# A change to a kernel

A Trainium2 kernel in raw Bass. Each change is traced through the code before it is run; then its result is given, and at the end why.

## The kernel

This version passes the check below. Parts that the changes do not touch are left out, as marked.

~~~python
from contextlib import ExitStack
import numpy as np
import concourse.bass as bass
from concourse import mybir
F32 = mybir.dt.float32
BF16 = mybir.dt.bfloat16
I32 = mybir.dt.int32
U32 = mybir.dt.uint32
ALU = mybir.AluOpType
ACT = mybir.ActivationFunctionType
AX_X = mybir.AxisListType.X
PAD, BOS, EOS, ROW, SEP = 10, 11, 12, 13, 14
# ... lines 13 to 15 left out
RSQRT_MAGIC = 1597463007.0
BELOW_ALL = -3.0e38
def tower_kernel(nc, x, token_table, pos_table, row_table, col_table, w_spatial, tok_gamma, tok_beta,
                 W_q, W_k, W_v, W_o, attn_gamma, attn_beta, g1, g2, W1, b1, W2, b2, out):
    B, T = x.shape
    D = token_table.shape[1]
# ... lines 22 to 25 left out
    H = 8
    HD = D // H
    HG = 32
    G = g1.shape[1]
    E = g2.shape[2]
    NE = G * E
    NR = 1 + G
    FF = W1.shape[3]
    FC = FF // 128
    P = 128
    N = B * T
    CH = 4
    NCH = B // CH
# ... lines 39 to 43 left out
    W_BUFS = 4
# ... lines 45 to 49 left out
    with ExitStack() as ctx:
        def sb(name, shape, dt=F32):
            return ctx.enter_context(nc.sbuf_tensor(name, shape, dt))
# ... lines 53 to 56 left out
        def area(name, words):
            whole = sb(name, [P, words])
            used = [0]
            def take(shape, dt=F32):
                n = int(np.prod(shape[1:])) * mybir.dt.size(dt) // 4
                lo = used[0]
                used[0] += n
                assert used[0] <= words, (name, used[0])
                v = whole[0:shape[0], lo:lo + n]
                if dt != F32:
                    v = v.bitcast(dt)
                dims = " ".join(f"d{i}" for i in range(len(shape) - 1))
                return v.rearrange(f"p ({dims}) -> p {dims}", **{f"d{i}": d for i, d in enumerate(shape[1:-1])})
            def again():
                used[0] = 0
            return take, again
        ident = sb("ident", [P, P])
# ... lines 74 to 78 left out
        head_mask = sb("head_mask", [P, H])
        descending = sb("descending", [P, E])
        region_start = sb("region_start", [P, NE])
        destination = sb("destination", [P, B, PICKS], I32)
        lane = sb("lane", [P, 1])
        w_T = sb("w_T", [P, 5, P])
# ... lines 85 to 89 left out
        g12 = sb("g12", [P, NR * E])
        b2_sb = sb("b2_sb", [NE, D])
        EW = FF + FC + FC * D
        experts = sb("experts", [P, NE, EW])
# ... lines 94 to 99 stand in the diff
        var = sb("var", [P, B])
        rstd = sb("rstd", [P, B])
        nt_y = sb("nt_y", [P, B])
# ... lines 103 to 109 stand in the diff
        b1_raw = take([NE, FF])
        table = take([96, D])
        ids = take([96, T], I32)
# ... lines 113 to 115 left out
        codes = take([96, T], BF16)
        codes_by_seq = take([96, B, T], BF16)
        onehot = take([96, B, T])
# ... lines 119 to 135 stand in the diff
        xT_t = take([P, 2, P])
        hT_t = take([P, 2, FC, P])
        y_t = take([P, RING, D])
# ... lines 139 to 146 left out
        tab_e = take([1, P], I32)
        tab_r = take([1, P], I32)
        pad_at = take([1, NE], I32)
        y_in = experts[:].rearrange("p e w -> p (e w)")[:, 0:N * PICKS].rearrange("p (c n) -> p c n", c=NCH)
# ... lines 151 to 157 stand in the diff
        rest = sb("rest", [P, CH * NR, E])
        oh = [sb(f"oh{i}", [P, CH * NR, E]) for i in range(2)]
        top = [sb(f"top{i}", [P, CH * NR]) for i in range(2)]
        topi = sb("topi", [P, CH * NR])
        w_pair = [sb(f"w_pair{i}", [P, CH * NR]) for i in range(2)]
# ... lines 163 to 165 left out
        slot = sb("slot", [P, CH, NE])
        slot_oh = sb("slot_oh", [P, CH, NE])
        slot_sum = sb("slot_sum", [P, NE])
        per_group = sb("per_group", [P, CH, 4, G])
# ... lines 170 to 175 left out
        S = [psum("S0"), psum("S1")]
        PT = [psum("PT0"), psum("PT1")]
        M0, M1, M2, M3 = psum("M0"), psum("M1"), psum("M2"), psum("M3")
# ... lines 179 to 181 left out
        def s(name):
            if name not in names:
                names[name] = sem(name)
            return names[name]
        def at(t, b):
            return t[:, b] if isinstance(b, int) else t[:, bass.ds(b, 1)].squeeze(1)
        def some(t, b, n):
            return t[:, b:b + n] if isinstance(b, int) else t[:, bass.ds(b, n)]
        def ge(eng, name, n):
            if not (isinstance(n, int) and n <= 0):
                eng.wait_ge(s(name), n)
# ... lines 193 to 196 left out
        class Steps:
            def __init__(self, eng, name, per):
                self.eng, self.sem, self.per, self.k, self.round = eng, s(name), per, 0, 0
            def start(self, r):
                assert self.k in (0, self.per), (self.k, self.per)
                self.k, self.round = 0, r
            def did(self, ins):
                ins.then_inc(self.sem, 1)
                self.k += 1
            def ready(self):
                self.eng.wait_ge(self.sem, self.round * self.per + self.k)
            def then(self, ins):
                self.did(ins)
                self.ready()
        W_SP, W_Q, W_K, W_V, W_O = range(5)
# ... lines 212 to 215 left out
        def _(sp):
            sp.wait_ge(s("ids_zero"), 1)
            for k in range(3):
                sp.dma_start(ids[32 * k:32 * k + B, :], x).then_inc(s("ids_in"), 16)
# ... lines 220 to 224 left out
            for t_, v_ in ((gam_t, tok_gamma), (bet_t, tok_beta), (gam_a, attn_gamma), (bet_a, attn_beta)):
                sp.dma_start(t_[:], across(v_)).then_inc(s("pos_in"), 16)
            sp.wait_ge(s("table_zero"), 1)
            sp.dma_start(table[0:VOCAB, :], token_table).then_inc(s("table_in"), 16)
            sp.dma_start(g12[:, 0:G], g1).then_inc(s("g_in"), 16)
            for g in range(G):
                sp.dma_start(g12[:, G + g * E:G + (g + 1) * E], g2[g]).then_inc(s("g_in"), 16)
# ... lines 232 to 279 left out
        def _(pool):
            nc.gpsimd.memset(ids[:], 0).then_inc(s("ids_zero"), 1)
            nc.gpsimd.memset(table[:], 0.0).then_inc(s("table_zero"), 1)
            nc.gpsimd.memset(ident[:], 0.0).then_inc(s("pool_set"), 1)
            nc.gpsimd.memset(ones[:], 1.0).then_inc(s("pool_set"), 1)
            nc.gpsimd.memset(pick_seq[:], 0.0).then_inc(s("pool_set"), 1)
            nc.gpsimd.memset(head_mask[:], 1.0).then_inc(s("pool_set"), 1)
# ... lines 287 to 308 left out
            nc.gpsimd.affine_select(out=head_mask[:], in_=head_mask[:], compare_op=ALU.is_ge, fill=0.0, base=0,
                                    pattern=[[-HD, H]], channel_multiplier=1).then_inc(s("head_set"), 1)
            pool.wait_ge(s("head_set"), 1)
            nc.gpsimd.affine_select(out=head_mask[:], in_=head_mask[:], compare_op=ALU.is_ge, fill=0.0, base=HD - 1,
                                    pattern=[[HD, H]], channel_multiplier=-1).then_inc(s("head_mask_ready"), 1)
# ... lines 314 to 326 left out
            nc.gpsimd.memset(payload[:], 0.0).then_inc(s("router_consts"), 1)
            nc.gpsimd.memset(pad_rows[:], 0.0).then_inc(s("pad_zero"), 1)
            pool.wait_ge(s("pad_zero"), 1)
# ... lines 330 to 345 stand in the diff
                pool.reg_mov(out_tiles[k], 1)
            with pool.Fori(0, NT // RING) as it:
                for r in range(RING):
# ... lines 349 to 355 left out
        def _(pe):
            pe.wait_ge(s("ident_ready"), 1)
            pe.wait_ge(s("w_in"), 16 * 7)
            for i in range(4):
                nc.tensor.transpose(M0[:, 128 * i:128 * i + 128], w_raw[:, i, :], ident[:]).then_inc(s("wT"), 1)
            nc.tensor.transpose(M1[:, 0:128], w_raw[:, 4, :], ident[:]).then_inc(s("wT"), 1)
            nc.tensor.transpose(M2[:, 0:MAX_H], rc_raw[:, :], ident[0:MAX_H, 0:MAX_H]).then_inc(s("wT"), 1)
            pe.wait_ge(s("rcT_ready"), 2)
            pe.wait_ge(s("w_T"), 1)
# ... lines 365 to 377 left out
            pe.wait_ge(s("w_T"), 5)
# ... lines 379 to 383 left out
                                     start=True, stop=True).then_inc(s("embedded"), 1)
            def x_transpose(b, j):
                pe.wait_ge(s("xa"), b + 1)
# ... lines 387 to 405 stand in the diff
                    pe.wait_ge(s("probs"), 2 * b + k + 1)
                    ge(pe, f"probsT{k}", b)
                    for i in range(4):
                        ins = nc.tensor.transpose(PT[k][:, 128 * i:128 * i + 128], probs[:, j % 2, 4 * k + i, :],
                                                  ident[:])
                    ins.then_inc(s(f"probsT_ps{k}"), 1)
            def context(b, j):
                pe.wait_ge(s("v_heads"), b + 1)
# ... lines 414 to 416 left out
                for h in range(H):
                    q = HG * (h % 4)
                    ins = nc.tensor.matmul(M3[q:q + HG, 128 * (h // 4):128 * (h // 4) + 128],
                                           v_heads[:, j % 2, h, :], probsT[:, h, :], start=True, stop=True)
                ins.then_inc(s("cT_ps"), 1)
            def context_back(b, j):
                pe.wait_ge(s("cT_heads"), b + 1)
                for k in range(2):
                    ins = nc.tensor.transpose(M3[:, 256 + 128 * k:384 + 128 * k], cT_heads[:, k, :], ident[:])
                ins.then_inc(s("c_ps"), 1)
            def out_proj(b, j):
# ... lines 428 to 446 stand in the diff
                ge(pe, "picked_all", c)
                for q in range(CH):
                    o = M2[:, NE * q:NE * (q + 1)]
                    nc.tensor.matmul(o, ones[:], picked_before[:], start=True, stop=False)
                    for q2 in range(q):
# ... lines 452 to 460 stand in the diff
                    if not (last and j + 2 >= CH):
# ... lines 462 to 479 stand in the diff
            x_transpose(1, 1)
            qkv(1, 1)
            chunk(0)
# ... lines 483 to 488 stand in the diff
            nc.tensor.matmul(M2[:, 448:512], ones[:], picked_before[:], start=True, stop=True
                             ).then_inc(s("counts_ps"), 1)
            pe.wait_ge(s("tile_tab"), 2)
# ... lines 492 to 494 left out
            def tile_in(it, r):
                pe.wait_ge(s(f"tile_loaded{r}"), it * 16 + 16)
                nc.tensor.transpose(x_bank[r % 2][:, 0:128], x_t[:, r, 0:D], ident[:]).then_inc(s("xT_t_ps"), 1)
# ... lines 498 to 504 left out
            def tile_down(it, r):
# ... lines 506 to 508 left out
                for k in range(FC):
                    pe.wait_ge(s(f"hT{k}"), it * RING + r + 1)
                    ins = nc.tensor.matmul(y_bank[r % 2][:, 0:128], hT_t[:, r % 2, k, :], w2[:, k, :],
                                           start=(k == 0), stop=(k == FC - 1))
                ins.then_inc(s("y_ps"), 1)
# ... lines 514 to 519 left out
            def tiles(it, last):
                lo = slice(it * RING, it * RING + RING) if isinstance(it, int) else bass.ds(it * RING, RING)
                pe.load(regs, tab_e[0:1, lo])
                for r in range(RING):
                    ahead(tile_in, it, r + 2, last)
# ... lines 525 to 530 stand in the diff
                    ins = nc.tensor.transpose(S[0][0:NE, 128 * q:128 * q + 128], combine[:, c * CH + q, :], ident[:])
                ins.then_inc(s("combT_ps"), 1)
                pe.wait_ge(s("combT"), c + 1)
                ge(pe, "bias_added", c)
                for q in range(CH):
                    ins = nc.tensor.matmul(S[1][:, 128 * q:128 * q + 128], combT[:, 128 * q:128 * q + 128], b2_sb[:],
                                           start=True, stop=True)
                ins.then_inc(s("bias_ps"), 1)
            pe.wait_ge(s("bias_added"), NCH)
            pe.wait_ge(s("table_ready"), 3)
            pe.wait_ge(s("experts_in"), 16 * 2 * G)
# ... lines 542 to 549 left out
        def _(act):
            act.wait_ge(s("wT"), 5)
            for i in range(5):
                src = M0[:, 128 * i:128 * i + 128] if i < 4 else M1[:, 0:128]
                nc.scalar.activation(w_T[:, i, :], src, ACT.Copy, scale=HD ** -0.5 if i == W_Q else 1.0
                                     ).then_inc(s("w_T"), 1)
# ... lines 556 to 574 stand in the diff
                    act.wait_ge(s(f"probsT_ps{k}"), b + 1)
                    ge(act, "cT_ps", b)
                    nc.scalar.copy(probsT[:, 4 * k:4 * k + 4, :].rearrange("p h t -> p (h t)"), PT[k][:, :]
                                   ).then_inc(s(f"probsT{k}"), 1)
            def context_copy(b, j):
                act.wait_ge(s("cT_ps"), b + 1)
                ge(act, "c_ps", b)
                nc.scalar.copy(cT_heads[:, :, :].rearrange("p k t -> p (k t)"), M3[:, 0:256]
# ... lines 583 to 635 stand in the diff
            for r in range(RING):
                row = act.snap(regs[r], min_val=0, max_val=NE * REGION - P)
                act.dma_start(x_rows[bass.ds(row, P), :], pad_rows[:]).then_inc(s("padded_third"), 16)
            for c in range(NCH):
                act.wait_ge(s("combT_ps"), c + 1)
                ge(act, "bias_ps", c)
                nc.scalar.copy(combT[:], S[0][0:NE, 0:512]).then_inc(s("combT"), 1)
            act.wait_ge(s("experts_in"), 16 * 2 * G)
# ... lines 644 to 651 left out
            def relu(it, r):
                act.wait_ge(s("w1_now"), it * RING + r + 1)
                act.wait_ge(s("h_ps0"), it * RING + r + 1)
                nc.scalar.activation(hT_t[:, r % 2, 0, :], h_bank[0][r % 2][:, 0:128], ACT.Relu,
                                     bias=w_now[:, r % W_BUFS, FF:FF + 1]).then_inc(s("hT0"), 1)
# ... lines 657 to 659 left out
            def tiles(it, last):
# ... lines 661 to 680 left out
            act.wait_ge(s("stored"), 16 * NCH)
        @block.vector
        def _(dve):
            V = nc.vector
            newton = Steps(dve, "newton_steps", 10)
            moments = Steps(dve, "moments_steps", 6)
            def mean_var(rnd, n, mean_, lo=0):
                even, odd = stats[:, lo:lo + n, 0:3], stats[:, lo:lo + n, 3:6]
                a_, b_, s_, v_ = nt_a[:, 0:n], nt_b[:, 0:n], nt_s[:, 0:n], var[:, 0:n]
                moments.start(rnd)
                moments.did(V.tensor_tensor(a_, even[:, :, 1], odd[:, :, 1], ALU.add))
                moments.did(V.tensor_tensor(b_, even[:, :, 1], odd[:, :, 1], ALU.subtract))
                moments.then(V.scalar_tensor_tensor(s_, even[:, :, 2], D * LN_EPS, odd[:, :, 2], ALU.add, ALU.add))
# ... lines 694 to 704 stand in the diff
            tk = Steps(dve, "token_steps", 24)
            tk.start(0)
# ... lines 707 to 721 left out
            V.tensor_copy(rc_T[0:HALF, 32:32 + MAX_H], M2[0:HALF, 0:MAX_H]).then_inc(s("rcT_ready"), 1)
            V.tensor_copy(rc_T[HALF:D, 64:64 + MAX_W], M2[HALF:D, 0:MAX_W]).then_inc(s("rcT_ready"), 1)
# ... lines 724 to 731 left out
            for k, most in ((1, MAX_H - 1), (2, MAX_W - 1)):
                part = slice(32 * k, 32 * k + 32)
                V.tensor_tensor(fl[k][part, :], run[k][part, 0:T], grid[part, :], ALU.mult).then_inc(s("emit"), 1)
# ... lines 735 to 748 left out
            V.tensor_copy(table[32:64, :], M2[32:64, 0:D]).then_inc(s("table_full"), 1)
            V.tensor_copy(table[64:96, :], M2[64:96, 0:D]).then_inc(s("table_full"), 1)
            dve.wait_ge(s("b1T_ps"), FC)
            for k in range(FC):
                V.tensor_copy(experts[:, :, FF + k], M3[:, 128 * k:128 * k + NE]).then_inc(s("b1T"), 1)
# ... lines 754 to 762 left out
            for c in range(NCH):
                dve.wait_ge(s("embedded"), c * CH + CH)
                V.tensor_tensor(h[:, c * CH:(c + 1) * CH, :], emb_bank[c][:, :].rearrange("p (a d) -> p a d", a=CH),
                                wide_d(pos, CH), ALU.add).then_inc(s("emb_done"), 1)
# ... lines 767 to 769 left out
            dve.wait_ge(s("emb_stats"), B)
# ... lines 771 to 773 left out
            for q in range(B):
                ins = V.tensor_scalar(h[:, q, :], h[:, q, :], mean[:, q:q + 1], rstd[:, q:q + 1], ALU.subtract,
# ... lines 776 to 778 left out
            V.tensor_tensor(h[:], h[:], wide_d(bet_t, B), ALU.add).then_inc(s("h0_here"), 1)
            dve.wait_ge(s("h0_here"), 1)
            for q in range(B):
                ins = V.bn_stats(stats[:, q, :], h[:, q, :])
            ins.then_inc(s("h0_stats"), 1)
# ... lines 784 to 812 stand in the diff
                dve.wait_ge(s("o_ps"), b + 1)
                V.tensor_tensor(y[:, j, :], M3[:, 0:128], xa[:, j, :], ALU.add).then_inc(s("y"), 1)
            def residual_stats(b, j):
# ... lines 816 to 847 stand in the diff
            def best(src, one_hot, value):
                route.then(V.tensor_reduce(value[:], src[:], AX_X, ALU.max))
                route.then(V.tensor_tensor(rt_a[:], src[:], wide(value[:]), ALU.is_ge))
# ... lines 851 to 854 left out
            def experts_of(t):
                return t[:].rearrange("p (a r) e -> p a r e", r=NR)[:, :, 1:NR, :]
            def groups_of(t):
                return t[:].rearrange("p (a r) e -> p a r e", r=NR)[:, :, 0, :]
            def by_tile(t):
                return t.rearrange("p a (g e) -> p a g e", e=E)
            def times(dst, experts, groups):
                for q in range(CH):
                    ins = V.tensor_tensor(dst[:, q], experts[:, q], groups[:, q].unsqueeze(2).broadcast_to([P, G, E]),
                                          ALU.mult)
                return ins
            def take_logits(c):
                dve.wait_ge(s("logits_ps"), c + 1)
                V.tensor_copy(logits[:].rearrange("p r e -> p (r e)"), M2[:, 0:RG * E]).then_inc(s("logits"), 1)
            def first_picks(c):
                dve.wait_ge(s("router_consts"), 9)
                dve.wait_ge(s("logits"), c + 1)
                route.start(c)
                best(logits, oh[0], top[0])
                route.then(V.scalar_tensor_tensor(rest[:], oh[0][:], BELOW_ALL, logits[:], ALU.mult, ALU.add))
            def second_picks(c):
                best(rest, oh[1], top[1])
# ... lines 877 to 907 stand in the diff
                    place.then(V.tensor_reduce(pick_vals[:, :, k, :], pg_prod[:], AX_X, ALU.add))
                ge(dve, "dispatched", c * (16 * CH * PICKS))
                for k in range(2):
                    V.tensor_tensor(payload[:, :, 2 * k:2 * k + 2, D + 1], pick_vals[:, :, k, 2:4],
                                    w_pair[k][:].rearrange("p (a r) -> p a r", r=NR)[:, :, 0:1].broadcast_to(
                                        [P, CH, 2]), ALU.mult).then_inc(s("payload_ready"), 1)
                V.tensor_copy(pick_row[:].rearrange("p a (k i) -> p a k i", k=2), pick_vals[:, :, :, 0:2]
                              ).then_inc(s("payload_ready"), 1)
                V.tensor_copy(payload[:, :, :, D:D + 1].bitcast(I32).squeeze(3), some(destination, c * CH, CH)
                              ).then_inc(s("payload_ready"), 1)
                V.tensor_reduce(slot_sum[:], picked[:].rearrange("p a e -> p e a"), AX_X, ALU.add
                                ).then_inc(s("picked_red"), 1)
                dve.wait_ge(s("picked_red"), c + 1)
# ... lines 921 to 927 stand in the diff
                for j in range(CH):
                    b = c * CH + j
# ... lines 930 to 973 stand in the diff
            counts = picked_n[:]
            tt.then(V.tensor_copy(counts, M2[:, 448:512]))
            tt.then(V.tensor_scalar(tile_cnt_i[:], counts, float(P - 1), None, ALU.add))
# ... lines 977 to 991 left out
            V.tensor_scalar(tile_tab[:, 0:1], tile_tab[:, 0:1], float(NE - 1), None, ALU.min
                            ).then_inc(s("tile_tab"), 1)
# ... lines 994 to 999 stand in the diff
                V.tensor_tensor(h[:, c * CH:(c + 1) * CH, :], h[:, c * CH:(c + 1) * CH, :],
                                S[1][:, :].rearrange("p (a d) -> p a d", a=CH), ALU.add).then_inc(s("bias_added"), 1)
# ... lines 1002 to 1004 left out
            def relu(it, r):
                dve.wait_ge(s("h_ps1"), it * RING + r + 1)
                V.tensor_scalar(hT_t[:, r % 2, 1, :], h_bank[1][r % 2][:, 0:128],
                                w_now[:, r % W_BUFS, FF + 1:FF + 2], 0.0, ALU.add, ALU.max).then_inc(s("hT1"), 1)
# ... lines 1009 to 1018 left out
            def tiles(it, last):
# ... lines 1020 to 1032 left out
            for c in range(NCH):
# ... lines 1034 to 1037 left out
                for j in range(PICKS):
                    ins = V.tensor_tensor(hc, hc, picks[:, :, j, :], ALU.add)
                    if j < PICKS - 1:
                        fin.then(ins)
                ins.then_inc(s("summed"), 1)
# ... lines 1043 to 1063 left out
~~~

## The check

Each version is built for the chip and then run in the instruction-level simulator with its race detector on. The run must end, and the outputs must be finite and agree with the reference within bounds. A version can fail by a data race, a semaphore race, a deadlock, NaN or inf, wrong values, a read of memory that it has not written, or a refusal by the build. The simulator fills memory that was never written with NaN and refuses most reads of bytes that still belong to an earlier tile.

## Change 1, to the kernel above

~~~diff
--- before.py
+++ after.py
@@ -94,6 +94,7 @@
         h = sb("h", [P, B, D])
         xa_mean = sb("xa_mean", [P, B])
         xa_rstd = sb("xa_rstd", [P, B])
+        xa_shift = sb("xa_shift", [P, B])
         combine = sb("combine", [P, B, NE])
         stats = sb("stats", [P, B, 6])
         mean = sb("mean", [P, B])
@@ -103,7 +104,8 @@
         nt_a = sb("nt_a", [P, B])
         nt_b = sb("nt_b", [P, B])
         nt_s = sb("nt_s", [P, B])
-        take, again = area("stage_area", 7472)
+        shift = sb("shift", [P, CH])
+        take, again = area("stage_area", 7584)
         w_raw = take([P, 5, P])
         rc_raw = take([MAX_H, D])
         rc_T = take([P, 96])
@@ -119,17 +121,16 @@
         again()
         xa = take([P, CH, D])
         xaT = take([P, 2, P])
-        qT = take([P, 2, P])
+        qkT = take([P, 2, 2, P])
         k_heads = take([P, 2, H, P])
         v_heads = take([P, 2, H, HG])
         neg_max = take([P, 2, H])
-        row_sum = take([P, 2, H])
         row_inv = take([P, 2, H])
         probs = take([P, 2, H, P])
         probsT = take([P, H, P])
         cT_heads = take([P, 2, P])
         cx = take([P, 2, D])
-        cxT = take([P, 2, P])
+        cxT = take([P, P])
         again()
         w_now = take([P, W_BUFS, FF + FC])
         x_t = take([P, RING, ROWLEN])
@@ -151,7 +152,7 @@
         y = sb("y", [P, CH, D])
         yn = sb("yn", [P, CH, D])
         xf = sb("xf", [P, CH, D])
-        xfT = sb("xfT", [P, P])
+        xfT = sb("xfT", [P, CH, P])
         logits = sb("logits", [P, CH * NR, E])
         rt_a = sb("rt_a", [P, CH * NR, E])
         rt_b = sb("rt_b", [P, CH * NR, E])
@@ -330,16 +331,37 @@
             nc.gpsimd.memset(pad_rows[:, D:D + 1].bitcast(I32), N * PICKS).then_inc(s("pad_rows_ready"), 1)
             pool.wait_ge(s("embedded"), B)
             nc.gpsimd.memset(v_heads[:], 0.0).then_inc(s("v_zero"), 1)
-            chunk_rows = pool.alloc_register("chunk_rows")
-            pool.reg_mov(chunk_rows, CH + 4)
-            with pool.Fori(0, NCH) as c:
-                pool.wait_ge(s("payload_ready"), chunk_rows)
-                pool.reg_add(chunk_rows, chunk_rows, CH + 4)
-                for q in range(CH):
+            pool.wait_ge(s("v_zero"), 1)
+            nc.gpsimd.memset(v_heads[:, :, :, HD:HD + 1].squeeze(3), 1.0).then_inc(s("v_zero"), 1)
+            def keys(b, j):
+                pool.wait_ge(s("qkT"), b + 1)
+                for k in range(2):
+                    nc.gpsimd.tensor_tensor(k_heads[:, j % 2, 4 * k:4 * k + 4, :],
+                                            qkT[:, j % 2, 1:2, :].broadcast_to([P, 4, P]),
+                                            head_mask[:, 4 * k:4 * k + 4].unsqueeze(2).broadcast_to([P, 4, P]),
+                                            ALU.mult).then_inc(s("k_heads"), 1)
+            def dispatch(c, tiles):
+                pool.wait_ge(s("payload_copied"), CH * (c + 1))
+                pool.wait_ge(s("payload_ready"), 4 * (c + 1))
+                for q in tiles:
                     for j in range(PICKS):
                         nc.gpsimd.indirect_dma_start(
                             x_rows, bass.IndirectOffsetOnAxis(ap=pick_row[:, q, j:j + 1], axis=0),
                             payload[:, q, j, :], None).then_inc(s("dispatched"), 16)
+            pool.wait_ge(s("head_mask_ready"), 1)
+            keys(0, 0)
+            keys(1, 1)
+            with pool.Fori(0, NCH - 2) as c:
+                for j in range(CH):
+                    keys(c * CH + j + 2, j)
+            for c in (NCH - 2, NCH - 1):
+                for j in range(CH):
+                    if c * CH + j + 2 < B:
+                        keys(c * CH + j + 2, j)
+                    if j < 2:
+                        dispatch(c - 2, range(2 * j, 2 * j + 2))
+            dispatch(NCH - 2, range(CH))
+            dispatch(NCH - 1, range(CH))
             out_tiles = [pool.alloc_register(f"out_tiles{k}") for k in range(2)]
             last_row = pool.to_reg(N * PICKS - 1)
             for k in range(2):
@@ -387,19 +409,17 @@
                 nc.tensor.transpose(M0[:, 0:128], xa[:, j, :], ident[:]).then_inc(s("xaT_ps"), 1)
             def qkv(b, j):
                 pe.wait_ge(s("xaT"), b + 1)
-                ge(pe, "k_heads", 2 * b)
-                nc.tensor.matmul(M2[:, 0:128], w_T[:, W_K, :], xaT[:, j % 2, :], start=True, stop=True
-                                 ).then_inc(s("k_ps"), 1)
                 ge(pe, "v_heads", b)
                 nc.tensor.matmul(M1[:, 0:128], w_T[:, W_Q, :], xaT[:, j % 2, :], start=True, stop=True)
-                nc.tensor.matmul(M1[:, 128:256], xaT[:, j % 2, :], w_T[:, W_V, :], start=True, stop=True
-                                 ).then_inc(s("qv_ps"), 1)
+                nc.tensor.matmul(M1[:, 128:256], w_T[:, W_K, :], xaT[:, j % 2, :], start=True, stop=True)
+                nc.tensor.matmul(M1[:, 256:384], xaT[:, j % 2, :], w_T[:, W_V, :], start=True, stop=True
+                                 ).then_inc(s("qkv_ps"), 1)
             def scores(b, j):
-                pe.wait_ge(s("qT"), b + 1)
+                pe.wait_ge(s("qkT"), b + 1)
                 for k in range(2):
                     pe.wait_ge(s("k_heads"), 2 * b + k + 1)
                     ge(pe, "probs", 2 * b - 1 + k)
-                    nc.tensor.matmul(S[k][:, :], qT[:, j % 2, :], k_heads[:, j % 2, 4 * k:4 * k + 4, :].rearrange(
+                    nc.tensor.matmul(S[k][:, :], qkT[:, j % 2, 0, :], k_heads[:, j % 2, 4 * k:4 * k + 4, :].rearrange(
                         "p h s -> p (h s)"), start=True, stop=True).then_inc(s(f"scores{k}"), 1)
             def probs_transpose(b, j):
                 for k in range(2):
@@ -428,19 +448,21 @@
                 pe.wait_ge(s("cx"), b + 1)
                 nc.tensor.transpose(M0[:, 128:256], cx[:, j % 2, :], ident[:]).then_inc(s("cxT_ps"), 1)
                 pe.wait_ge(s("cxT"), b + 1)
-                nc.tensor.matmul(M3[:, 0:128], cxT[:, j % 2, :], w_T[:, W_O, :], start=True, stop=True
+                nc.tensor.matmul(M3[:, 0:128], cxT[:], w_T[:, W_O, :], start=True, stop=True
                                  ).then_inc(s("o_ps"), 1)
+            def router_rows(c):
+                ge(pe, "slot", c)
+                pe.wait_ge(s("xf"), CH * (c + 1))
+                for q in range(CH):
+                    ins = nc.tensor.transpose(M2[:, 128 * q:128 * q + 128], xf[:, q, :], ident[:])
+                ins.then_inc(s("xfT_ps"), 1)
             def router_logits(c):
+                pe.wait_ge(s("g_in"), 16 * (1 + G))
+                pe.wait_ge(s("xfT"), c + 1)
                 for q in range(CH):
-                    pe.wait_ge(s("xf"), c * CH + q + 1)
-                    ge(pe, "xfT", c * CH + q)
-                    nc.tensor.transpose(M0[:, 128:256], xf[:, q, :], ident[:]).then_inc(s("xfT_ps"), 1)
-                    pe.wait_ge(s("xfT"), c * CH + q + 1)
-                    if q == 0:
-                        pe.wait_ge(s("g_in"), 16 * (1 + G))
-                    ins = nc.tensor.matmul(M2[:, NR * E * q:NR * E * (q + 1)], xfT[:], g12[:], start=True, stop=True)
+                    ins = nc.tensor.matmul(M2[:, NR * E * q:NR * E * (q + 1)], xfT[:, q, :], g12[:], start=True,
+                                           stop=True)
                 ins.then_inc(s("logits_ps"), 1)
-                pe.wait_ge(s("logits"), c + 1)
             def router_ranks(c):
                 pe.wait_ge(s("router_consts"), 9)
                 pe.wait_ge(s("picked"), c + 1)
@@ -452,9 +474,9 @@
                         nc.tensor.matmul(o, ones[:], picked[:, q2, :], start=False, stop=False)
                     ins = nc.tensor.matmul(o, earlier[:], picked[:, q, :], start=False, stop=True)
                 ins.then_inc(s("rank_ps"), 1)
-                pe.wait_ge(s("slot"), c + 1)
             def chunk(c):
                 last = isinstance(c, int) and c == NCH - 1
+                post = not (isinstance(c, int) and c == 0)
                 for j in range(CH):
                     b = c * CH + j
                     probs_transpose(b, j)
@@ -462,18 +484,17 @@
                         x_transpose(b + 2, (j + 2) % CH)
                     if not (last and j + 1 >= CH):
                         scores(b + 1, (j + 1) % CH)
+                    if post and j == 2:
+                        router_rows(c - 1)
                     context(b, j)
+                    if post and j == 2:
+                        router_logits(c - 1)
+                    if post and j == 3:
+                        router_ranks(c - 1)
                     if not (last and j + 2 >= CH):
                         qkv(b + 2, (j + 2) % CH)
                     context_back(b, j)
                     out_proj(b, j)
-                    if not (isinstance(c, int) and c == 0):
-                        if j == 2:
-                            ge(pe, "k_heads", 2 * b + 6 if not last else 2 * B)
-                            router_logits(c - 1)
-                        if j == 3:
-                            ge(pe, "k_heads", 2 * b + 6 if not last else 2 * B)
-                            router_ranks(c - 1)
             x_transpose(0, 0)
             qkv(0, 0)
             scores(0, 0)
@@ -483,6 +504,7 @@
             with pe.Fori(1, NCH - 1) as c:
                 chunk(c)
             chunk(NCH - 1)
+            router_rows(NCH - 1)
             router_logits(NCH - 1)
             router_ranks(NCH - 1)
             pe.wait_ge(s("picked_all"), NCH)
@@ -525,6 +547,7 @@
                     ahead(tile_up, it, r + 1, last)
                     tile_down(it, r)
             pe.wait_ge(s("b2_in"), 16)
+            pe.wait_ge(s("combine"), NCH)
             for c in range(NCH):
                 ge(pe, "combT", c)
                 for q in range(CH):
@@ -556,19 +579,18 @@
             def x_copy(b, j):
                 act.wait_ge(s("xaT_ps"), b + 1)
                 nc.scalar.copy(xaT[:, j % 2, :], M0[:, 0:128]).then_inc(s("xaT"), 1)
-            def qv_copy(b, j):
-                act.wait_ge(s("qv_ps"), b + 1)
-                nc.scalar.copy(qT[:, j % 2, :], M1[:, 0:128]).then_inc(s("qT"), 1)
+            def qkv_copy(b, j):
+                act.wait_ge(s("qkv_ps"), b + 1)
+                nc.scalar.copy(qkT[:, j % 2, :, :].rearrange("p k t -> p (k t)"), M1[:, 0:256]).then_inc(s("qkT"), 1)
                 if isinstance(b, int) and b == 0:
-                    act.wait_ge(s("v_zero"), 1)
-                nc.scalar.copy(v_heads[:, j % 2, :, 0:HD], M1[:, 128:256].rearrange("p (h d) -> p h d", d=HD)
+                    act.wait_ge(s("v_zero"), 2)
+                nc.scalar.copy(v_heads[:, j % 2, :, 0:HD], M1[:, 256:384].rearrange("p (h d) -> p h d", d=HD)
                                ).then_inc(s("v_heads"), 1)
             def exps(b, j, k):
                 act.wait_ge(s("neg_max"), 2 * b + k + 1)
                 for i in range(4):
                     ins = nc.scalar.activation(probs[:, j % 2, 4 * k + i, :], S[k][:, 128 * i:128 * i + 128], ACT.Exp,
-                                               bias=neg_max[:, j % 2, 4 * k + i:4 * k + i + 1],
-                                               accum_out=row_sum[:, j % 2, 4 * k + i:4 * k + i + 1])
+                                               bias=neg_max[:, j % 2, 4 * k + i:4 * k + i + 1])
                 ins.then_inc(s("probs"), 1)
             def probsT_copy(b, j):
                 for k in range(2):
@@ -583,53 +605,88 @@
                                ).then_inc(s("cT_heads"), 1)
             def cxT_copy(b, j):
                 act.wait_ge(s("cxT_ps"), b + 1)
-                nc.scalar.copy(cxT[:, j % 2, :], M0[:, 128:256]).then_inc(s("cxT"), 1)
-            def for_router(c):
+                nc.scalar.copy(cxT[:], M0[:, 128:256]).then_inc(s("cxT"), 1)
+            def normed_in(b, j):
+                ge(act, "y", b - CH + 1)
+                nc.scalar.activation(xa[:, j, :], at(h, b), ACT.Identity, bias=some(xa_shift, b, 1),
+                                     scale=some(xa_rstd, b, 1)).then_inc(s("xa"), 1)
+            def attention_normed(c):
+                act.wait_ge(s("y_moments"), c + 1)
+                ge(act, "h1_kept", c)
+                for q in range(CH):
+                    nc.scalar.activation(yn[:, q, :], y[:, q, :], ACT.Identity, bias=shift[:, q:q + 1],
+                                         scale=rstd[:, q:q + 1]).then_inc(s("y_norm"), 1)
+            def keep_hidden(c):
                 act.wait_ge(s("h1_here"), c + 1)
                 nc.scalar.copy(some(h, c * CH, CH), yn[:]).then_inc(s("h1_kept"), 1)
+            def hidden_normed(c):
+                act.wait_ge(s("h1_moments"), c + 1)
+                ge(act, "payload_copied", c * CH)
                 for q in range(CH):
-                    act.wait_ge(s("xfT_ps"), c * CH + q + 1)
-                    nc.scalar.copy(xfT[:], M0[:, 128:256]).then_inc(s("xfT"), 1)
+                    nc.scalar.activation(xf[:, q, :], yn[:, q, :], ACT.Identity, bias=shift[:, q:q + 1],
+                                         scale=rstd[:, q:q + 1]).then_inc(s("xf"), 1)
+            def xfT_copy(c):
+                act.wait_ge(s("xfT_ps"), c + 1)
+                nc.scalar.copy(xfT[:].rearrange("p q t -> p (q t)"), M2[:, :]).then_inc(s("xfT"), 1)
+            def payloads(c, tiles):
                 act.wait_ge(s("router_consts"), 9)
+                act.wait_ge(s("xf"), CH * (c + 1))
                 ge(act, "dispatched", c * (16 * CH * PICKS))
-                for q in range(CH):
+                for q in tiles:
                     nc.scalar.copy(payload[:, q, :, 0:D], xf[:, q, :].unsqueeze(1).broadcast_to([P, PICKS, D])
-                                   ).then_inc(s("payload_ready"), 1)
+                                   ).then_inc(s("payload_copied"), 1)
             def gaps(c):
                 act.wait_ge(s("top_gap"), c + 1)
                 nc.scalar.activation(w_pair[1][:], w_pair[1][:], ACT.Exp).then_inc(s("gap_exp"), 1)
             def chunk(c):
                 last = isinstance(c, int) and c == NCH - 1
+                post = not (isinstance(c, int) and c == 0)
                 for j in range(CH):
                     b = c * CH + j
                     probsT_copy(b, j)
                     if not (last and j + 2 >= CH):
                         x_copy(b + 2, (j + 2) % CH)
+                    if post and j == 2:
+                        xfT_copy(c - 1)
                     context_copy(b, j)
                     if not (last and j + 2 >= CH):
-                        qv_copy(b + 2, (j + 2) % CH)
+                        qkv_copy(b + 2, (j + 2) % CH)
                     if not (last and j + 1 >= CH):
                         exps(b + 1, (j + 1) % CH, 0)
                     cxT_copy(b, j)
                     if not (last and j + 1 >= CH):
                         exps(b + 1, (j + 1) % CH, 1)
-                    if not (isinstance(c, int) and c == 0):
+                    if not (last and j + 3 >= CH):
+                        normed_in(b + 3, (j + 3) % CH)
+                    if post:
+                        if j == 0:
+                            attention_normed(c - 1)
+                        if j == 1:
+                            keep_hidden(c - 1)
+                            hidden_normed(c - 1)
                         if j == 2:
-                            for_router(c - 1)
-                        if j == 3:
                             gaps(c - 1)
+                        if j >= 2:
+                            payloads(c - 1, range(2 * j - 4, 2 * j - 2))
+            act.wait_ge(s("xa_moments"), 1)
+            for b in range(3):
+                normed_in(b, b)
             x_copy(0, 0)
-            qv_copy(0, 0)
+            qkv_copy(0, 0)
             x_copy(1, 1)
-            qv_copy(1, 1)
+            qkv_copy(1, 1)
             exps(0, 0, 0)
             exps(0, 0, 1)
             chunk(0)
             with act.Fori(1, NCH - 1) as c:
                 chunk(c)
             chunk(NCH - 1)
-            for_router(NCH - 1)
+            attention_normed(NCH - 1)
+            keep_hidden(NCH - 1)
+            hidden_normed(NCH - 1)
+            xfT_copy(NCH - 1)
             gaps(NCH - 1)
+            payloads(NCH - 1, range(CH))
             act.wait_ge(s("table_ready"), 3)
             regs = [act.alloc_register(f"expert{r}") for r in range(RING)]
             act.load(regs, pad_at[0:1, 2 * RING:3 * RING])
@@ -694,11 +751,13 @@
                 moments.did(V.tensor_scalar(mean_, a_, 0.5, None, ALU.mult))
                 moments.then(V.scalar_tensor_tensor(b_, b_, 0.25, b_, ALU.mult, ALU.mult))
                 moments.then(V.scalar_tensor_tensor(v_, s_, 1.0 / D, b_, ALU.mult, ALU.add))
-            def inv_std(rnd, n, dst):
+            def inv_std(rnd, n, dst, steps=range(3)):
                 v_, y_, a_, b_ = var[:, 0:n], nt_y[:, 0:n], nt_a[:, 0:n], nt_b[:, 0:n]
-                newton.start(rnd)
-                newton.then(V.tensor_scalar(y_.bitcast(I32), v_.bitcast(I32), -0.5, RSQRT_MAGIC, ALU.mult, ALU.add))
-                for k in range(3):
+                if steps[0] == 0:
+                    newton.start(rnd)
+                    newton.then(V.tensor_scalar(y_.bitcast(I32), v_.bitcast(I32), -0.5, RSQRT_MAGIC, ALU.mult,
+                                                ALU.add))
+                for k in steps:
                     newton.then(V.tensor_tensor(a_, y_, y_, ALU.mult))
                     newton.then(V.scalar_tensor_tensor(b_, a_, -0.5, v_, ALU.mult, ALU.mult))
                     newton.then(V.scalar_tensor_tensor(y_ if k < 2 else dst, b_, 1.5, y_, ALU.add, ALU.mult))
@@ -784,29 +843,21 @@
             dve.wait_ge(s("h0_stats"), 1)
             mean_var(1, B, xa_mean[:])
             inv_std(1, B, xa_rstd[:])
+            V.scalar_tensor_tensor(xa_shift[:], xa_mean[:], -1.0, xa_rstd[:], ALU.mult, ALU.mult
+                                   ).then_inc(s("xa_moments"), 1)
             LN_ROUNDS = 2
-            def normed_in(b, j):
-                V.tensor_scalar(xa[:, j, :], at(h, b), some(xa_mean, b, 1), some(xa_rstd, b, 1), ALU.subtract,
-                                ALU.mult).then_inc(s("xa"), 1)
-            def keys(b, j):
-                dve.wait_ge(s("k_ps"), b + 1)
-                for k in range(2):
-                    V.tensor_tensor(k_heads[:, j % 2, 4 * k:4 * k + 4, :],
-                                    M2[:, 0:128].unsqueeze(1).broadcast_to([P, 4, P]),
-                                    head_mask[:, 4 * k:4 * k + 4].unsqueeze(2).broadcast_to([P, 4, P]), ALU.mult
-                                    ).then_inc(s("k_heads"), 1)
             def maxima(b, j):
                 for k in range(2):
                     dve.wait_ge(s(f"scores{k}"), b + 1)
                     V.tensor_reduce(neg_max[:, j % 2, 4 * k:4 * k + 4], S[k][:, :].rearrange("p (h s) -> p h s", h=4),
                                     AX_X, ALU.max, negate=True).then_inc(s("neg_max"), 1)
             def normed_context(b, j):
-                dve.wait_ge(s("probs"), 2 * b + 2)
-                V.reciprocal(row_inv[:, j % 2, :], row_sum[:, j % 2, :]).then_inc(s("row_inv"), 1)
+                heads = M3[:, 256:512].rearrange("p (h d) -> p h d", d=HG)
+                dve.wait_ge(s("c_ps"), b + 1)
+                V.reciprocal(row_inv[:, j % 2, :], heads[:, :, HD]).then_inc(s("row_inv"), 1)
                 dve.wait_ge(s("row_inv"), b + 1)
-                dve.wait_ge(s("c_ps"), b + 1)
                 V.tensor_tensor(cx[:, j % 2, :].rearrange("p (h d) -> p h d", d=HD),
-                                M3[:, 256:512].rearrange("p (h d) -> p h d", d=HG)[:, :, 0:HD],
+                                heads[:, :, 0:HD],
                                 row_inv[:, j % 2, :].unsqueeze(2).broadcast_to([P, H, HD]), ALU.mult
                                 ).then_inc(s("cx"), 1)
             def residual(b, j):
@@ -816,32 +867,34 @@
                 dve.wait_ge(s("y"), b + 1)
                 V.bn_stats(stats[:, j, :], y[:, j, :]).then_inc(s("y_stats"), 1)
             after = Steps(dve, "after_attention_steps", 2)
-            route = Steps(dve, "router_steps", 19)
+            route = Steps(dve, "router_steps", 18)
             place = Steps(dve, "place_steps", 10)
-            def attention_norm(c):
+            def for_act(name):
+                V.scalar_tensor_tensor(shift[:], mean[:, 0:CH], -1.0, rstd[:, 0:CH], ALU.mult, ALU.mult
+                                       ).then_inc(s(name), 1)
+            def attention_moments(c):
                 dve.wait_ge(s("y_stats"), c * CH + CH)
+                ge(dve, "xf", c * CH)
                 mean_var(c * 2 + LN_ROUNDS, CH, mean[:, 0:CH])
-                inv_std(c * 2 + LN_ROUNDS, CH, rstd[:, 0:CH])
-                ge(dve, "h1_kept", c)
-                for q in range(CH):
-                    V.tensor_scalar(yn[:, q, :], y[:, q, :], mean[:, q:q + 1], rstd[:, q:q + 1], ALU.subtract,
-                                    ALU.mult).then_inc(s("y_norm"), 1)
+                inv_std(c * 2 + LN_ROUNDS, CH, rstd[:, 0:CH], (0,))
+            def attention_inv_std(c):
+                inv_std(c * 2 + LN_ROUNDS, CH, rstd[:, 0:CH], (1, 2))
+                for_act("y_moments")
             def hidden(c):
                 dve.wait_ge(s("y_norm"), c * CH + CH)
                 after.start(c)
                 after.then(V.tensor_tensor(yn[:], yn[:], wide_d(gam_a, CH), ALU.mult))
                 after.then(V.tensor_tensor(yn[:], yn[:], wide_d(bet_a, CH), ALU.add))
                 V.tensor_tensor(yn[:], yn[:], some(h, c * CH, CH), ALU.add).then_inc(s("h1_here"), 1)
+            def hidden_moments(c):
                 dve.wait_ge(s("h1_here"), c + 1)
                 for q in range(CH):
                     V.bn_stats(stats[:, CH + q, :], yn[:, q, :]).then_inc(s("h1_stats"), 1)
-            def hidden_norm(c):
                 dve.wait_ge(s("h1_stats"), c * CH + CH)
                 mean_var(c * 2 + LN_ROUNDS + 1, CH, mean[:, 0:CH], CH)
+            def hidden_inv_std(c):
                 inv_std(c * 2 + LN_ROUNDS + 1, CH, rstd[:, 0:CH])
-                for q in range(CH):
-                    V.tensor_scalar(xf[:, q, :], yn[:, q, :], mean[:, q:q + 1], rstd[:, q:q + 1], ALU.subtract,
-                                    ALU.mult).then_inc(s("xf"), 1)
+                for_act("h1_moments")
             RG = CH * NR
             def wide(v):
                 return v.unsqueeze(2).broadcast_to([P, RG, E])
@@ -877,31 +930,36 @@
                 V.tensor_tensor(w_pair[1][:], top[1][:], top[0][:], ALU.subtract).then_inc(s("top_gap"), 1)
                 route.then(V.tensor_tensor(rt_a[:], oh[0][:], oh[1][:], ALU.add))
                 times(by_tile(picked[:]), experts_of(rt_a), groups_of(rt_a)).then_inc(s("picked"), 1)
-            def pick_weights(c):
+            def pair_weights(c):
+                dve.wait_ge(s("rank_ps"), c + 1)
+                V.tensor_tensor(slot[:], M2[:, 0:CH * NE].rearrange("p (a e) -> p a e", a=CH),
+                                region_start[:].unsqueeze(1).broadcast_to([P, CH, NE]), ALU.add
+                                ).then_inc(s("slot"), 1)
                 dve.wait_ge(s("gap_exp"), c + 1)
                 route.then(V.tensor_scalar(w_pair[0][:], w_pair[1][:], 1.0, None, ALU.add))
                 route.then(V.reciprocal(w_pair[0][:], w_pair[0][:]))
                 route.then(V.tensor_tensor(w_pair[1][:], w_pair[1][:], w_pair[0][:], ALU.mult))
+            def combine_weights(c):
                 route.then(V.tensor_tensor(rest[:], oh[0][:], wide(w_pair[0][:]), ALU.mult))
                 route.then(V.tensor_tensor(rt_b[:], oh[1][:], wide(w_pair[1][:]), ALU.mult))
                 route.then(V.tensor_tensor(rt_b[:], rest[:], rt_b[:], ALU.add))
-                route.then(times(by_tile(some(combine, c * CH, CH)), experts_of(rt_b), groups_of(rt_b)))
+                times(by_tile(some(combine, c * CH, CH)), experts_of(rt_b), groups_of(rt_b)).then_inc(s("combine"), 1)
+                dve.wait_ge(s("combine"), c + 1)
+            def rows_of(k):
+                for q in range(CH):
+                    ins = V.tensor_tensor(by_tile(slot_oh[:])[:, q], experts_of(oh[k])[:, q], by_tile(slot[:])[:, q],
+                                          ALU.mult)
+                place.then(ins)
+                place.then(V.tensor_reduce(per_group[:, :, k, :], by_tile(slot_oh[:]), AX_X, ALU.add))
+            def first_rows(c):
+                dve.wait_ge(s("slot"), c + 1)
+                place.start(c)
+                for k in range(2):
+                    place.did(V.tensor_copy(per_group[:, :, 2 + k, :],
+                                            w_pair[k][:].rearrange("p (a r) -> p a r", r=NR)[:, :, 1:NR]))
+                rows_of(0)
             def placing(c):
-                place.start(c)
-                dve.wait_ge(s("rank_ps"), c + 1)
-                V.tensor_tensor(slot[:], M2[:, 0:CH * NE].rearrange("p (a e) -> p a e", a=CH),
-                                region_start[:].unsqueeze(1).broadcast_to([P, CH, NE]), ALU.add
-                                ).then_inc(s("slot"), 1)
-                dve.wait_ge(s("slot"), c + 1)
-                for k in range(2):
-                    for q in range(CH):
-                        ins = V.tensor_tensor(by_tile(slot_oh[:])[:, q], experts_of(oh[k])[:, q], by_tile(slot[:])[:, q],
-                                              ALU.mult)
-                    place.then(ins)
-                    place.then(V.tensor_reduce(per_group[:, :, k, :], by_tile(slot_oh[:]), AX_X, ALU.add))
-                for k in range(2):
-                    place.then(V.tensor_copy(per_group[:, :, 2 + k, :],
-                                             w_pair[k][:].rearrange("p (a r) -> p a r", r=NR)[:, :, 1:NR]))
+                rows_of(1)
                 for k in range(2):
                     place.then(V.tensor_tensor(pg_prod[:], per_group[:],
                                                groups_of(oh[k]).unsqueeze(2).broadcast_to([P, CH, 4, G]), ALU.mult))
@@ -921,7 +979,6 @@
                 V.tensor_tensor(picked_sum[:], picked_sum[:], slot_sum[:], ALU.add).then_inc(s("picked_acc"), 1)
                 dve.wait_ge(s("picked_acc"), c + 1)
                 V.tensor_copy(picked_before[:], picked_sum[:]).then_inc(s("picked_all"), 1)
-            dve.wait_ge(s("head_mask_ready"), 1)
             def chunk(c):
                 last = isinstance(c, int) and c == NCH - 1
                 post = not (isinstance(c, int) and c == 0)
@@ -930,44 +987,28 @@
                     if not (last and j + 1 >= CH):
                         maxima(b + 1, (j + 1) % CH)
                     if post:
-                        if j == 0:
-                            attention_norm(c - 1)
-                        if j == 1:
-                            hidden(c - 1)
-                            hidden_norm(c - 1)
-                        if j == 3:
-                            first_picks(c - 1)
-                            second_picks(c - 1)
+                        (attention_moments, hidden, take_logits, pair_weights)[j](c - 1)
                     normed_context(b, j)
-                    if not (last and j + 2 >= CH):
-                        keys(b + 2, (j + 2) % CH)
+                    if post:
+                        (attention_inv_std, hidden_moments, first_picks, first_rows)[j](c - 1)
                     residual(b, j)
                     residual_stats(b, j)
-                    if not (last and j + 3 >= CH):
-                        normed_in(b + 3, (j + 3) % CH)
+                    if post and j == 1:
+                        hidden_inv_std(c - 1)
                     if post and j == 2:
-                        take_logits(c - 1)
-                if post:
-                    pick_weights(c - 1)
-                    placing(c - 1)
-            for b in range(3):
-                normed_in(b, b)
-            keys(0, 0)
+                        second_picks(c - 1)
+                    if post and j == 3:
+                        placing(c - 1)
+                        combine_weights(c - 1)
             maxima(0, 0)
-            keys(1, 1)
             chunk(0)
             with dve.Fori(1, NCH - 1) as c:
                 chunk(c)
             chunk(NCH - 1)
             last_c = NCH - 1
-            attention_norm(last_c)
-            hidden(last_c)
-            hidden_norm(last_c)
-            take_logits(last_c)
-            first_picks(last_c)
-            second_picks(last_c)
-            pick_weights(last_c)
-            placing(last_c)
+            for stage in (attention_moments, attention_inv_std, hidden, hidden_moments, hidden_inv_std, take_logits,
+                          first_picks, second_picks, pair_weights, first_rows, placing):
+                stage(last_c)
             tt = Steps(dve, "tile_table_steps", 12)
             tt.start(0)
             dve.wait_ge(s("counts_ps"), 1)
@@ -994,6 +1035,7 @@
             dve.wait_ge(s("tab_ps"), 2)
             V.tensor_copy(tab_e[0:1, :], M2[0:1, 0:128]).then_inc(s("table_ready"), 1)
             V.tensor_copy(tab_r[0:1, :], M2[0:1, 128:256]).then_inc(s("table_ready"), 1)
+            combine_weights(last_c)
             for c in range(NCH):
                 dve.wait_ge(s("bias_ps"), c + 1)
                 dve.wait_ge(s("h1_kept"), c + 1)
~~~

### Trace

1. Hunks, in order.
- `xa_shift`, `shift`: new SBUF tensors. `stage_area` becomes 7584 words.
- Stage two: `qT` becomes `qkT` [P,2,2,P], `row_sum` is gone, `cxT` becomes single.
- `xfT` becomes [P,CH,P].
- Pool: `v_zero` twice, `keys` moves here, `dispatch` moves around it. `payload_copied` is new.
- PE: K goes to M1. Router rows, logits and ranks use M2 and are interleaved. `combine` is awaited before the bias part.
- ACT: `qkv_copy`, `exps` without `accum_out`, `normed_in`, `attention_normed`, `keep_hidden`, `hidden_normed`, `xfT_copy`, `payloads`.
- DVE: `inv_std` split by `steps`, `xa_shift`, keys and norms removed, row sum read from M3, `for_act`, route count 18, placing split, new chunk order, last `combine_weights` moved to after `table_ready`.

2. Stage area. xa 512, xaT 256, qkT 512, k_heads 2048, v_heads 512, neg_max 16, row_inv 16, probs 2048, probsT 1024, cT_heads 256, cx 256, cxT 128 add up to 7584, which equals the constant.

3. Step counts. Before, `route` had 3+4 steps in `pick_weights`. Now there are 3+3, because the last one increments `combine`, so 19 becomes 18. `place`: 2 `did` copies, 2 x 2 in `rows_of`, 4 products and reductions, total 10. `newton`: seed plus 3 for `(0,)`, then 6 for `(1, 2)`, total 10. All agree with their constants.

4. Pool coverage. The constants imply NCH: `dispatch(c - 2, ...)` for NCH-2 and NCH-1, then NCH-2 and NCH-1, covers every chunk if NCH is 4. The line setting B is not printed. With B = 16, keys run 0, 1, then 2..9 in the loop, then 10..15. Could Pool block? `dispatch(0)` comes after keys(10) and keys(11), whose K values come from PE chunk 2, j = 0 and 1. ACT awaits `dispatched` for `payloads(1)` at chunk 2, j = 2, which is later. `payload_ready` rises by 2+1+1 = 4 per chunk, as awaited. No cycle here.

5. Keys buffers. Does `qkv_copy(b + 2)` overwrite `qkT[:, j % 2]` while Pool reads it for b? It waits for `qkv_ps`, and PE issues that qkv after `scores(b + 1)`, having waited for `k_heads` of b and b+1. Closed. `k_heads` of b+2 waits for `qkT`, which follows the completed scores(b) by the same chain. Pool reads only SBUF here, so the PSUM ban in the Trainium skill ("PSUM — Partial Sum Buffer") is kept.

6. Row sums. `v_heads[..., HD]` is set to 1.0 after the zeroing, with a wait between, and ACT waits `v_zero` 2 and writes only 0:HD. Row HD of each 32-row head group in M3 is then the sum of exps, and after `context_back` it is `heads[:, :, HD]`. The second DVE operation has one PSUM tensor and one SBUF tensor. Closed.

7. M2. `router_rows(c)` waits `slot` c, so the ranks of the previous chunk have been read. Logits wait `xfT`, so ACT has read the transposes. Ranks wait `picked`, which follows DVE's read of the logits. One user at a time.

8. xa. `normed_in(b)` waits for `y` at b-3, meaning `residual(b-4)` has read the same slot. PE's transpose of b-4 had already been awaited through `xaT_ps`. Closed. Its inputs `xa_shift`, `xa_rstd` and `h` precede `xa_moments`.

9. shift and rstd. `hidden_inv_std(c)` rewrites both after `hidden(c)` waited for `y_norm` at 4c+4, so ACT has finished its first reads. The next `attention_moments` waits `xf` at c*CH, covering the second reads. Closed.

10. y. The norm that reads y used to be on DVE, in one queue with `residual`. Now ACT reads it: `nc.scalar.activation(yn[:, q, :], y[:, q, :], ...)`. `y` is [P, CH, D], so chunk c+1 reuses the slots of chunk c. What keeps `residual` of the next chunk behind those reads?
Take chunk 1, j = 0, b = 4. DVE issues `maxima(5)`, `attention_moments(0)`, `normed_context(4)`, `attention_inv_std(0)`, which raises `y_moments` to 1, then `residual(4, 0)`:
`dve.wait_ge(s("o_ps"), b + 1)` (value 5), then `V.tensor_tensor(y[:, j, :], M3[:, 0:128], xa[:, j, :], ALU.add)`, writing y[:, 0, :].
ACT in the same j issues `cxT_copy(4)`, `exps(5, 1, 1)`, `normed_in(7)`, then `attention_normed(0)`, whose first activation reads y[:, 0, :].

11. Possible orderings for that pair. `o_ps` 5 comes from `out_proj(4)`, which needs `cx` and `cxT` at 5. The ACT part of that, `cxT_copy(4)`, is issued before `attention_normed(0)`, so it proves nothing about the later read. `y_norm` is awaited only in `hidden(0)`, at j = 1, after this write. `ge(dve, "xf", c * CH)` at c = 0 waits for nothing, and for c > 0 concerns the previous chunk. In the other direction, `normed_in(7)` waits `y` at 4, meaning b = 3 is done, not b = 4, and `attention_normed(0)` waits only `y_moments` 1. Neither access is ordered against the other.

12. Which way it would fall: after `cxT_copy(4)`, ACT still has four Exp activations and a norm before its read, while PE has one matmul before the write and DVE at most `attention_inv_std(0)`, whose `y_moments` the read awaits too. The Trainium skill ("Trainium Architecture — The Big Picture") says the engines run in parallel and synchronise only through semaphores. The write may land first, and sequence 0 would be normalised from sequence 4's sum. The same pair recurs at chunk 2 with `b = 8` and at chunk 3 with `b = 12`. Slots 1 to 3 are safe, since `hidden` waits for all four `y_norm` before `residual` at j = 1.

13. Remaining places. yn: `attention_normed` waits `h1_kept`, and the DVE statistics precede `y_moments`. xf: `hidden_normed` waits `payload_copied`, and PE's reads were awaited through `xfT_ps`. payload and pick_row: the DVE and ACT writes wait `dispatched` at its full count. combine: PE waits for NCH before its transposes. For a cycle at j = 1: ACT's `hidden_normed(c-1)` needs DVE past `residual(b, 1)`, which needs `cxT_copy(b)`, issued earlier. At j = 2, PE's `router_rows` needs only ACT work from the end of j = 1. No deadlock is seen.

14. Weighing. Counts, area, banks and the other buffers close. The one open fault is y[:, 0, :]: the DVE write in `residual` at j = 0 against the ACT read in `attention_normed`, with no wait in either direction. Its first occurrence is in chunk 1. Wrong values could follow from it, but the race detector should meet the unordered pair before any output is compared. The forecast is a data race.

Verdict before the run: it fails with a data race (chance of passing: 4 in 100).

### Result

The version failed with a data race.

~~~text
RaceCondition: Single-core race (core 0)
READ(y) without proper synchronization with prior op WRITE(y) which is DVE instruction #175, but this READ is only synchronized with DVE instructions through #174.
Prior Instruction I-4073 : DVE TensorTensor wait:S[o_ps]>=R[DVE_tmp_4041] out=[dt.float32@y_set:[[512, 128], [1, 128]]] in=[dt.float32@M3_set:[[512, 128], [1, 128]], dt.float32@stage_area_set:[[7584, 128], [1, 128]]] op=AluOpType.add  update:S[y]++1
Current Instruction I-2955 : ACT Activation wait:S[h1_kept]>=R[Activation_tmp_2952] out=[dt.float32@yn_set:[[512, 128], [1, 128]]] in=[dt.float32@y_set:[[512, 128], [1, 128]], dt.float32@shift_set:[[4, 128], [1, 1]], dt.float32@rstd_set:[[16, 128], [1, 1]], 0] func=ActivationFunctionType.Identity  update:S[y_norm]++1
~~~

## Trying a fix

Steps 10 to 12 of the trace found this fault. DVE I-4073, which waits only for `o_ps`, is the add in `residual` that writes `y`; ACT I-2955, which waits for `h1_kept`, is the first activation of `attention_normed` reading it. Nothing makes the add wait for `y_norm`.

~~~diff
--- before.py
+++ after.py
@@ -862,4 +862,5 @@
                                 ).then_inc(s("cx"), 1)
             def residual(b, j):
+                ge(dve, "y_norm", b - CH + 1)
                 dve.wait_ge(s("o_ps"), b + 1)
                 V.tensor_tensor(y[:, j, :], M3[:, 0:128], xa[:, j, :], ALU.add).then_inc(s("y"), 1)
~~~

At b = 4 the wait needs one `y_norm`, so the ACT read of slot 0 precedes the overwrite; later slots get the matching count, and chunk 0 gets no wait. DVE has already raised `y_moments`, and the ACT work before `attention_normed` needs only `cx`, `neg_max` and `y` at b, all issued earlier, so no cycle forms. The remaining risk is a second fault hidden behind the first, perhaps in left-out lines; a pass is more likely. Chance of passing: 80 in 100.

The patched version passed the check.

The pass confirms that ordering the add after the read of slot 0 cures the fault. At j = 1 to 3 the same wait adds nothing, since `hidden` has already awaited all four `y_norm`. The overlap of the two at j = 0 is given up. "needs only `cx`, `neg_max` and `y`" holds of DVE's part: ACT also waits for PE, as for `cxT_ps`. The patched version was not run on a chip.

## Why change 1 failed

Only a semaphore can hold an overwrite on one engine behind a read on another: the rule comes from the code and the Trainium skill's overview of the engines. Before the change the read of `y` was DVE's own, in the queue that also held `residual`. On a chip the new chunk's sum could be normalised in place of the old one (not run), so wrong values are possible.

The trace in hindsight. Steps 10 and 11 decided it, by finding no wait in either direction for `y[:, 0, :]`.

Step 4 is false where it says "`dispatch(0)` comes after keys(10) and keys(11)". At c = 2, j = 0, Pool issues keys(10) and then the first half, `range(0, 2)`. Only the second half follows keys(11). The early half waits for counts that chunk 1 supplies, so the step's finding of no cycle stands.

Step 4 is also false where it says "The line setting B is not printed": `B, T = x.shape` is printed, and only the shape of `x` is missing. The B = 16 that it assumed is confirmed by the message's `rstd_set:[[16, 128]`, and hence NCH = 4.

Step 13 is too narrow where it says that `router_rows` "needs only ACT work from the end of j = 1": from chunk 2 on it also waits for `slot`, which DVE raised at j = 3 of the previous chunk. That wait closes no cycle either.

The failing run met the write before the read, as step 12 held possible. It did not settle the other closures, the absence of deadlock included; the patched version leaves that code as it is, and its pass agrees with them.

To carry over. When a read moves from the engine that later overwrites the buffer to another engine, look for a wait that holds the next overwrite of each slot behind the moved read. Check the first slot apart from those that a later wait happens to cover.
